# Layer-2 bank split between ScalarE and VectorE rebalanced, with the GpSimd sum chain and the closing schedule re-placed

A Trainium2 kernel in raw Bass, reviewed for correctness before it was run.

## The reference

~~~python
import numpy as np
import jax
import jax.numpy as jnp
def _softmax(x, axis=-1):
    return jax.nn.softmax(x, axis=axis)
def _gelu(x):
    return jax.nn.gelu(x, approximate=True)
def _silu(x):
    return jax.nn.silu(x)
def _sigmoid(x):
    return jax.nn.sigmoid(x)
def _layernorm(x, axis=-1, eps=1e-05):
    m = jnp.mean(x, axis=axis, keepdims=True)
    v = jnp.var(x, axis=axis, keepdims=True)
    return (x - m) / jnp.sqrt(v + eps)
def _scatter_add(tgt, idx, src, axis=0):
    return tgt.at[idx].add(src)
def _segment_sum(src, seg, n):
    return jax.ops.segment_sum(src, seg, n)
kernel_name = 'mk_dlrm_tower_d1_rec_r8_13831d'
def setup_inputs(seed: int=0):
    np.random.seed(seed)
    _w = jnp.asarray
    def _rec_inputs():
        import jax
        import jax.numpy as jnp
        _tk = jax.random.key(seed)
        dense_ctx = jax.random.normal(jax.random.fold_in(_tk, 190), (512, 16), jnp.float32)
        ids = jnp.stack([jax.random.randint(jax.random.fold_in(_tk, 200 + f), (512,), 0, v, jnp.int32) for f, v in enumerate([125000, 12500, 12500, 1000, 1250, 1000, 1000, 1250, 125000, 1250, 1000, 1250, 12500, 1000, 1250, 12500, 1250, 1250, 125000, 1250, 125000, 1250, 125000, 12500, 12500, 125000, 1000, 1250, 125000, 1250, 12500, 125000, 1250, 125000, 1250, 125000, 125000, 125000, 1250])], axis=1)
        tbl_0 = 0.05 * jax.random.normal(jax.random.fold_in(_tk, 500 + 0), (125000, 16), jnp.float32)
        tbl_1 = 0.05 * jax.random.normal(jax.random.fold_in(_tk, 500 + 1), (12500, 16), jnp.float32)
        tbl_2 = 0.05 * jax.random.normal(jax.random.fold_in(_tk, 500 + 2), (12500, 16), jnp.float32)
        tbl_3 = 0.05 * jax.random.normal(jax.random.fold_in(_tk, 500 + 3), (1000, 16), jnp.float32)
        tbl_4 = 0.05 * jax.random.normal(jax.random.fold_in(_tk, 500 + 4), (1250, 16), jnp.float32)
        tbl_5 = 0.05 * jax.random.normal(jax.random.fold_in(_tk, 500 + 5), (1000, 16), jnp.float32)
        tbl_6 = 0.05 * jax.random.normal(jax.random.fold_in(_tk, 500 + 6), (1000, 16), jnp.float32)
        tbl_7 = 0.05 * jax.random.normal(jax.random.fold_in(_tk, 500 + 7), (1250, 16), jnp.float32)
        tbl_8 = 0.05 * jax.random.normal(jax.random.fold_in(_tk, 500 + 8), (125000, 16), jnp.float32)
        tbl_9 = 0.05 * jax.random.normal(jax.random.fold_in(_tk, 500 + 9), (1250, 16), jnp.float32)
        tbl_10 = 0.05 * jax.random.normal(jax.random.fold_in(_tk, 500 + 10), (1000, 16), jnp.float32)
        tbl_11 = 0.05 * jax.random.normal(jax.random.fold_in(_tk, 500 + 11), (1250, 16), jnp.float32)
        tbl_12 = 0.05 * jax.random.normal(jax.random.fold_in(_tk, 500 + 12), (12500, 16), jnp.float32)
        tbl_13 = 0.05 * jax.random.normal(jax.random.fold_in(_tk, 500 + 13), (1000, 16), jnp.float32)
        tbl_14 = 0.05 * jax.random.normal(jax.random.fold_in(_tk, 500 + 14), (1250, 16), jnp.float32)
        tbl_15 = 0.05 * jax.random.normal(jax.random.fold_in(_tk, 500 + 15), (12500, 16), jnp.float32)
        tbl_16 = 0.05 * jax.random.normal(jax.random.fold_in(_tk, 500 + 16), (1250, 16), jnp.float32)
        tbl_17 = 0.05 * jax.random.normal(jax.random.fold_in(_tk, 500 + 17), (1250, 16), jnp.float32)
        tbl_18 = 0.05 * jax.random.normal(jax.random.fold_in(_tk, 500 + 18), (125000, 16), jnp.float32)
        tbl_19 = 0.05 * jax.random.normal(jax.random.fold_in(_tk, 500 + 19), (1250, 16), jnp.float32)
        tbl_20 = 0.05 * jax.random.normal(jax.random.fold_in(_tk, 500 + 20), (125000, 16), jnp.float32)
        tbl_21 = 0.05 * jax.random.normal(jax.random.fold_in(_tk, 500 + 21), (1250, 16), jnp.float32)
        tbl_22 = 0.05 * jax.random.normal(jax.random.fold_in(_tk, 500 + 22), (125000, 16), jnp.float32)
        tbl_23 = 0.05 * jax.random.normal(jax.random.fold_in(_tk, 500 + 23), (12500, 16), jnp.float32)
        tbl_24 = 0.05 * jax.random.normal(jax.random.fold_in(_tk, 500 + 24), (12500, 16), jnp.float32)
        tbl_25 = 0.05 * jax.random.normal(jax.random.fold_in(_tk, 500 + 25), (125000, 16), jnp.float32)
        tbl_26 = 0.05 * jax.random.normal(jax.random.fold_in(_tk, 500 + 26), (1000, 16), jnp.float32)
        tbl_27 = 0.05 * jax.random.normal(jax.random.fold_in(_tk, 500 + 27), (1250, 16), jnp.float32)
        tbl_28 = 0.05 * jax.random.normal(jax.random.fold_in(_tk, 500 + 28), (125000, 16), jnp.float32)
        tbl_29 = 0.05 * jax.random.normal(jax.random.fold_in(_tk, 500 + 29), (1250, 16), jnp.float32)
        tbl_30 = 0.05 * jax.random.normal(jax.random.fold_in(_tk, 500 + 30), (12500, 16), jnp.float32)
        tbl_31 = 0.05 * jax.random.normal(jax.random.fold_in(_tk, 500 + 31), (125000, 16), jnp.float32)
        tbl_32 = 0.05 * jax.random.normal(jax.random.fold_in(_tk, 500 + 32), (1250, 16), jnp.float32)
        tbl_33 = 0.05 * jax.random.normal(jax.random.fold_in(_tk, 500 + 33), (125000, 16), jnp.float32)
        tbl_34 = 0.05 * jax.random.normal(jax.random.fold_in(_tk, 500 + 34), (1250, 16), jnp.float32)
        tbl_35 = 0.05 * jax.random.normal(jax.random.fold_in(_tk, 500 + 35), (125000, 16), jnp.float32)
        tbl_36 = 0.05 * jax.random.normal(jax.random.fold_in(_tk, 500 + 36), (125000, 16), jnp.float32)
        tbl_37 = 0.05 * jax.random.normal(jax.random.fold_in(_tk, 500 + 37), (125000, 16), jnp.float32)
        tbl_38 = 0.05 * jax.random.normal(jax.random.fold_in(_tk, 500 + 38), (1250, 16), jnp.float32)
        _rk = jax.random.fold_in(_tk, 7)
        W_top1 = 0.05 * jax.random.normal(jax.random.fold_in(_tk, 801), (400, 512), jnp.float32)
        W_top2 = 0.0441942 * jax.random.normal(jax.random.fold_in(_tk, 802), (512, 256), jnp.float32)
        W_top3 = 0.0625 * jax.random.normal(jax.random.fold_in(_tk, 803), (256, 1), jnp.float32)
        b_top1 = jnp.zeros((512,), jnp.float32)
        b_top2 = jnp.zeros((256,), jnp.float32)
        return (dense_ctx, ids, tbl_0, tbl_1, tbl_2, tbl_3, tbl_4, tbl_5, tbl_6, tbl_7, tbl_8, tbl_9, tbl_10, tbl_11, tbl_12, tbl_13, tbl_14, tbl_15, tbl_16, tbl_17, tbl_18, tbl_19, tbl_20, tbl_21, tbl_22, tbl_23, tbl_24, tbl_25, tbl_26, tbl_27, tbl_28, tbl_29, tbl_30, tbl_31, tbl_32, tbl_33, tbl_34, tbl_35, tbl_36, tbl_37, tbl_38, W_top1, b_top1, W_top2, b_top2, W_top3)
    dense_ctx, ids, tbl_0, tbl_1, tbl_2, tbl_3, tbl_4, tbl_5, tbl_6, tbl_7, tbl_8, tbl_9, tbl_10, tbl_11, tbl_12, tbl_13, tbl_14, tbl_15, tbl_16, tbl_17, tbl_18, tbl_19, tbl_20, tbl_21, tbl_22, tbl_23, tbl_24, tbl_25, tbl_26, tbl_27, tbl_28, tbl_29, tbl_30, tbl_31, tbl_32, tbl_33, tbl_34, tbl_35, tbl_36, tbl_37, tbl_38, W_top1, b_top1, W_top2, b_top2, W_top3 = _rec_inputs()
    def _L0_rec_setup():
        import jax, jax.numpy as jnp
        import numpy as np
        B, F0, D = (256, 39, 16)
        CROSS = [128, 128, 128]
        key = jax.random.key(seed)
        k0, k1, k2, k3 = jax.random.split(key, 4)
        inputs = jax.random.normal(k0, (B, F0, D), dtype=jnp.float32)
        f0 = jax.random.normal(k1, (F0 * F0, CROSS[0]), dtype=jnp.float32) * 0.05
        f1 = jax.random.normal(k2, (CROSS[0] * F0, CROSS[1]), dtype=jnp.float32) * 0.05
        f2 = jax.random.normal(k3, (CROSS[1] * F0, CROSS[2]), dtype=jnp.float32) * 0.05
        return {'inputs': inputs, 'f0': f0, 'f1': f1, 'f2': f2}
    _L0_rec_all = _L0_rec_setup()
    _L0_rec_in = {k: v for k, v in _L0_rec_all.items() if k in ('f0', 'f1', 'f2')}
    del _L0_rec_all
    return {'dense_ctx': dense_ctx, 'ids': ids, 'tbl_0': tbl_0, 'tbl_1': tbl_1, 'tbl_2': tbl_2, 'tbl_3': tbl_3, 'tbl_4': tbl_4, 'tbl_5': tbl_5, 'tbl_6': tbl_6, 'tbl_7': tbl_7, 'tbl_8': tbl_8, 'tbl_9': tbl_9, 'tbl_10': tbl_10, 'tbl_11': tbl_11, 'tbl_12': tbl_12, 'tbl_13': tbl_13, 'tbl_14': tbl_14, 'tbl_15': tbl_15, 'tbl_16': tbl_16, 'tbl_17': tbl_17, 'tbl_18': tbl_18, 'tbl_19': tbl_19, 'tbl_20': tbl_20, 'tbl_21': tbl_21, 'tbl_22': tbl_22, 'tbl_23': tbl_23, 'tbl_24': tbl_24, 'tbl_25': tbl_25, 'tbl_26': tbl_26, 'tbl_27': tbl_27, 'tbl_28': tbl_28, 'tbl_29': tbl_29, 'tbl_30': tbl_30, 'tbl_31': tbl_31, 'tbl_32': tbl_32, 'tbl_33': tbl_33, 'tbl_34': tbl_34, 'tbl_35': tbl_35, 'tbl_36': tbl_36, 'tbl_37': tbl_37, 'tbl_38': tbl_38, 'W_top1': W_top1, 'b_top1': b_top1, 'W_top2': W_top2, 'b_top2': b_top2, 'W_top3': W_top3, 'L0_rec_f0': _L0_rec_in['f0'], 'L0_rec_f1': _L0_rec_in['f1'], 'L0_rec_f2': _L0_rec_in['f2']}
def reference(dense_ctx, ids, tbl_0, tbl_1, tbl_2, tbl_3, tbl_4, tbl_5, tbl_6, tbl_7, tbl_8, tbl_9, tbl_10, tbl_11, tbl_12, tbl_13, tbl_14, tbl_15, tbl_16, tbl_17, tbl_18, tbl_19, tbl_20, tbl_21, tbl_22, tbl_23, tbl_24, tbl_25, tbl_26, tbl_27, tbl_28, tbl_29, tbl_30, tbl_31, tbl_32, tbl_33, tbl_34, tbl_35, tbl_36, tbl_37, tbl_38, W_top1, b_top1, W_top2, b_top2, W_top3, L0_rec_f0, L0_rec_f1, L0_rec_f2):
    import jax
    import jax.numpy as jnp
    def _L0_rec_ref(inputs, f0, f1, f2):
        import jax, jax.numpy as jnp
        import numpy as np
        B, F0, D = (256, 39, 16)
        CROSS = [128, 128, 128]
        filters = [f0, f1, f2]
        x0 = inputs
        xk = inputs
        outs = []
        for W in filters:
            b, f, d = x0.shape
            g = xk.shape[1]
            z = jnp.einsum('bfd,bgd->bfgd', x0, xk).reshape(b, f * g, d)
            cur = jnp.einsum('bpd,pm->bmd', z, W)
            outs.append(cur)
            xk = cur
        result = jnp.concatenate(outs, axis=1)
        return jnp.sum(result, axis=-1)
    e = jnp.stack([tbl_0[ids[:, 0]], tbl_1[ids[:, 1]], tbl_2[ids[:, 2]], tbl_3[ids[:, 3]], tbl_4[ids[:, 4]], tbl_5[ids[:, 5]], tbl_6[ids[:, 6]], tbl_7[ids[:, 7]], tbl_8[ids[:, 8]], tbl_9[ids[:, 9]], tbl_10[ids[:, 10]], tbl_11[ids[:, 11]], tbl_12[ids[:, 12]], tbl_13[ids[:, 13]], tbl_14[ids[:, 14]], tbl_15[ids[:, 15]], tbl_16[ids[:, 16]], tbl_17[ids[:, 17]], tbl_18[ids[:, 18]], tbl_19[ids[:, 19]], tbl_20[ids[:, 20]], tbl_21[ids[:, 21]], tbl_22[ids[:, 22]], tbl_23[ids[:, 23]], tbl_24[ids[:, 24]], tbl_25[ids[:, 25]], tbl_26[ids[:, 26]], tbl_27[ids[:, 27]], tbl_28[ids[:, 28]], tbl_29[ids[:, 29]], tbl_30[ids[:, 30]], tbl_31[ids[:, 31]], tbl_32[ids[:, 32]], tbl_33[ids[:, 33]], tbl_34[ids[:, 34]], tbl_35[ids[:, 35]], tbl_36[ids[:, 36]], tbl_37[ids[:, 37]], tbl_38[ids[:, 38]]], axis=1)
    z = _L0_rec_ref(e, L0_rec_f0, L0_rec_f1, L0_rec_f2)
    z = z.reshape(z.shape[0], -1)
    h = jnp.concatenate([z, dense_ctx], axis=1)
    h = jnp.maximum(h @ W_top1 + b_top1, 0.0)
    h = jnp.maximum(h @ W_top2 + b_top2, 0.0)
    y = h @ W_top3
    return y
_drawn_inputs = setup_inputs
def setup_inputs(seed=0):
    import zlib
    import numpy as np
    out = dict(_drawn_inputs(seed))
    spreads = {'b_top1': (0.0, 0.606), 'b_top2': (0.0, 0.277)}
    factors = {'tbl_0': 4.509,
     'tbl_1': 5.386,
     'tbl_2': 4.883,
     'tbl_3': 4.85,
     'tbl_4': 4.601,
     'tbl_5': 5.189,
     'tbl_6': 4.726,
     'tbl_7': 5.001,
     'tbl_8': 4.654,
     'tbl_9': 4.774,
     'tbl_10': 4.887,
     'tbl_11': 4.596,
     'tbl_12': 4.591,
     'tbl_13': 4.516,
     'tbl_14': 4.54,
     'tbl_15': 4.704,
     'tbl_16': 5.168,
     'tbl_17': 4.831,
     'tbl_18': 5.114,
     'tbl_19': 5.088,
     'tbl_20': 4.816,
     'tbl_21': 4.712,
     'tbl_22': 4.611,
     'tbl_23': 4.922,
     'tbl_24': 4.428,
     'tbl_25': 4.716,
     'tbl_26': 4.528,
     'tbl_27': 5.025,
     'tbl_28': 4.306,
     'tbl_29': 4.847,
     'tbl_30': 5.014,
     'tbl_31': 4.45,
     'tbl_32': 5.172,
     'tbl_33': 4.855,
     'tbl_34': 4.718,
     'tbl_35': 4.548,
     'tbl_36': 4.839,
     'tbl_37': 5.321,
     'tbl_38': 4.76,
     'L0_rec_f1': 5.068,
     'L0_rec_f2': 8.0}
    for name, (base, spread) in spreads.items():
        noise = np.random.default_rng([zlib.crc32(name.encode()), seed]).standard_normal(out[name].shape)
        drawn = base * np.exp(spread * noise) if base else spread * noise
        out[name] = jnp.asarray(drawn.astype(out[name].dtype))
    for name, factor in factors.items():
        out[name] = (out[name] * factor).astype(out[name].dtype)
    return out
~~~

## The kernel before

This version passed the check below.

~~~python
from contextlib import ExitStack
import concourse.bass as bass
from concourse import mybir
F32 = mybir.dt.float32
F32R = mybir.dt.float32r
I32 = mybir.dt.int32
ALU = mybir.AluOpType
ACT = mybir.ActivationFunctionType
AX = mybir.AxisListType
P = 128
F = 39
D = 16
B = 512
M = 128
TB = P // D
NT = B // TB
GT = 4
NG = NT // GT
BT = B // P
SHIFTS = (F + 1) // 2
EXT = F + SHIFTS - 1
JC = 3
KC = JC * F
NC1 = -(-SHIFTS // JC)
KLAST = SHIFTS * F - (NC1 - 1) * KC
BANK = 512
FB = BANK // M
NB = -(-F // FB)
RING = 4
ACT_BANKS = (1, 3, 5, 7, 8)
POOL_SUMS = 3
DVE_BANKS = tuple(b for b in range(NB) if b not in ACT_BANKS)
NA = len(ACT_BANKS)
DVE_ADDS = NA - POOL_SUMS + 1
FG = F + 1
L1_AHEAD = 2
DEPTH = L1_AHEAD * GT + 1
H1, H2 = 512, 256
NDENSE = 16
BATCH = NT // BT
GATHERS = 3
CHUNK_AT = {(0, 7): 0, (1, 1): 1, (1, 6): 2, (2, 1): 3, (2, 6): 4, (3, 1): 5, (3, 6): 6, (3, 9): 7}
PAIRS_EARLY = (None, 1, 3, 5)
PAIRS_LATE = (0, 2, 4, 6)
GRAM_AFTER = 9
COPY_CUR1 = 2
CLOSE_AFTER = ((0, 1), (2,), (3,), (4,), ())
def fields(b):
    return range(b * FB, min(F, (b + 1) * FB))
DVE_PER_TILE = sum(len(fields(b)) for b in DVE_BANKS)
def dve_products_through(b):
    return sum(len(fields(x)) for x in DVE_BANKS if x <= b)
def cin_tower(nc, ids, tables, w0a, w0b, f1, f2, dense_t, w_top1, b_top1, w_top2, b_top2, w_top3,
              consts, scratch, y):
    with ExitStack() as ctx:
        def sb(name, shape, dt=F32):
            return ctx.enter_context(nc.sbuf_tensor(name, shape, dt))
        def ps(name, shape):
            return ctx.enter_context(nc.psum_tensor(name, shape, F32))
        def sem(name):
            return ctx.enter_context(nc.semaphore(name))
        idx = sb("idx", [P, BT, F], I32)
        one = sb("one", [P, 1])
        idx_batch = sb("idx_batch", [P, F], I32)
        looked = sb("looked", [P, F, D])
        ext = sb("ext", [P, D, EXT])
        const_sb = sb("const_sb", [P, P + TB])
        identity = const_sb[:, 0:P]
        same_sample = const_sb[:, P:P + TB]
        ws = sb("ws", [KC, NC1, M])
        w1_hi = sb("w1_hi", [P, F * M], F32R)
        w1_lo = sb("w1_lo", [P, F * M], F32R)
        w2 = sb("w2", [P, F, M])
        wt3 = sb("wt3", [P, H2 // P])
        bt1 = sb("bt1", [P, H1 // P])
        bt2 = sb("bt2", [P, H2 // P])
        e_pairs = sb("e_pairs", [P, GT, EXT])
        e_tile = sb("e_tile", [P, GT, EXT])
        pair_prod = sb("pair_prod", [P, 2, GT, KC])
        z = sb("z", [KC, 2, GT * P])
        cur1 = sb("cur1", [P, GT * P])
        cur1_hi = sb("cur1_hi", [P, GT, P], F32R)
        cur1_lo = sb("cur1_lo", [P, GT, P], F32R)
        act_prod = sb("act_prod", [P, NA, BANK])
        act_sum = sb("act_sum", [P, BANK])
        pool_sum = sb("pool_sum", [P, 2, BANK])
        dve_acc = sb("dve_acc", [P, 2, FB, M])
        dve_fold = sb("dve_fold", [P, FB // 2, M])
        cur2 = sb("cur2", [P, 2, M])
        e_block = sb("e_block", [P, 2, FG, TB])
        gram = sb("gram", [P, FG, B])
        w1_raw = gram[:, 0:-(-F * M // B), :].rearrange("p a b -> p (a b)")[:, 0:F * M]
        z1 = sb("z1", [P, B])
        ws_b = gram[0:KC, 32:34, :].rearrange("p a b -> p (a b)")[:, 0:NC1 * M]
        wt1 = sb("wt1", [P, 3, H1])
        wt1_dense = sb("wt1_dense", [NDENSE, H1])
        wt2 = sb("wt2", [P, H1 // P, H2])
        dense = sb("dense", [NDENSE, B])
        h1 = act_prod[:, 0:H1 // P, :]
        h2 = dve_acc[:, :, :, :].rearrange("p c j m -> p c (j m)")
        z3 = act_sum
        y_sb = pool_sum[0:1, 0, :]
        l2 = [ps(f"l2_{r}", [P, BANK]) for r in range(RING)]
        xp = [ps(f"xp_{r}", [P, BANK]) for r in range(2)]
        l1 = ps("l1", [P, BANK])
        gm = ps("gm", [P, BANK])
        ids_in = sem("ids_in")
        consts_in = sem("consts_in")
        w0_in = sem("w0_in")
        w1_in = sem("w1_in")
        w2_in = sem("w2_in")
        top_in = sem("top_in")
        one_made = sem("one_made")
        idx_copied = sem("idx_copied")
        gathered = sem("gathered")
        ext_main = sem("ext_main")
        ext_made = sem("ext_made")
        scratch_written = sem("scratch_written")
        e_pairs_in = sem("e_pairs_in")
        e_tile_in = [sem(f"e_tile_in_{q}") for q in range(GT)]
        ws_made = sem("ws_made")
        w1_hi_made = sem("w1_hi_made")
        w1_lo_made = sem("w1_lo_made")
        block_ones = sem("block_ones")
        pairs_made = sem("pairs_made")
        transposed = sem("transposed")
        z_copied = sem("z_copied")
        layer1_chunks = sem("layer1_chunks")
        cur1_copied = sem("cur1_copied")
        z1_made = sem("z1_made")
        hi_made = sem("hi_made")
        lo_made = sem("lo_made")
        layer2_bank = sem("layer2_bank")
        act_products = sem("act_products")
        dve_products = sem("dve_products")
        pool_adds = sem("pool_adds")
        dve_adds = sem("dve_adds")
        dve_folds = sem("dve_folds")
        cur2_made = sem("cur2_made")
        block_made = sem("block_made")
        gram_done = sem("gram_done")
        gram_copied = sem("gram_copied")
        z3_done = sem("z3_done")
        z3_copied = sem("z3_copied")
        top1_done = sem("top1_done")
        h1_made = sem("h1_made")
        top2_done = sem("top2_done")
        h2_made = sem("h2_made")
        top3_done = sem("top3_done")
        y_copied = sem("y_copied")
        y_out = sem("y_out")
        block = ctx.enter_context(nc.Block())
        def wait(eng, s, value):
            if not (isinstance(value, int) and value <= 0):
                eng.wait_ge(s, value)
        def groups(eng, body):
            first, last = 1, NG - 3
            for i in range(first):
                body(i, lambda n: n < NT)
            with eng.Fori(first, last) as i:
                body(i, lambda n: True)
            for i in range(last, NG):
                body(i, lambda n: n < NT)
        def slots_before(group, c):
            return group * NC1 + (c - 1 if c >= 2 else -1 if c == 1 else 0)
        def chunk_shifts(c):
            return min(JC, SHIFTS - c * JC)
        def wait_then(eng, s, value):
            eng.wait_ge(ids_in, 16)
            wait(eng, s, value)
        def batches(eng, body):
            for m in range(BATCH):
                body(m, m, 0)
            with eng.Fori(1, BT - 1) as t:
                for s in range(BATCH):
                    body(t * BATCH + s, s, t)
            for m in range((BT - 1) * BATCH, NT + DEPTH):
                body(m, m % BATCH, BT - 1)
        scratch_rows = scratch.rearrange("b (d f) -> (b d) f", f=EXT)
        @block.sync
        def _(sp):
            sp.dma_start(idx[:, :, :], ids.rearrange("(t p) f -> p t f", p=P)).then_inc(ids_in, 16)
            sp.dma_start(w1_raw.rearrange("g (f h) -> g f h", h=M),
                         f1.rearrange("(f g) h -> g f h", g=M)).then_inc(w1_in, 16)
            sp.dma_start(w2[:, :, :], f2.rearrange("(f h) m -> h f m", h=M)).then_inc(w2_in, 16)
            def write_batch(t):
                wait_then(sp, ext_made, t + 1)
                sp.dma_start(scratch[bass.ds(t * P, P), :],
                             ext[:, :, :].rearrange("p d f -> p (d f)")).then_inc(scratch_written, 16)
            group_rows = scratch_rows.rearrange("(g t p) f -> g p t f", t=GT, p=P)
            def load_pairs(group):
                sp.dma_start(e_pairs[:, :, :], group_rows[bass.ds(group, 1), :, :, :]
                             .rearrange("a p t f -> (a p) t f")).then_inc(e_pairs_in, 16)
            def load_tile(n, q):
                sp.dma_start(e_tile[:, q, :], scratch_rows[bass.ds(n * P, P), :]).then_inc(e_tile_in[q], 16)
            def loads(m, s, batch):
                n = m - DEPTH
                if not isinstance(m, int) or 0 <= n < NT - GT:
                    wait_then(sp, cur2_made, n + 1)
                    load_tile(n + GT, (s - DEPTH) % GT)
                if s % GT == GT - 1 and (not isinstance(m, int) or m < NT - GT):
                    if s == BATCH - 1:
                        write_batch(batch + 1)
                        sp.wait_ge(scratch_written, 16 * (batch + 2))
                    group = batch * (BATCH // GT) + s // GT + 1
                    wait_then(sp, pairs_made, group * NC1)
                    load_pairs(group)
            write_batch(0)
            sp.wait_ge(scratch_written, 16)
            load_pairs(0)
            for n in range(GT):
                load_tile(n, n)
            batches(sp, loads)
            sp.wait_ge(y_copied, 1)
            sp.dma_start(y.rearrange("b o -> o b"), y_sb).then_inc(y_out, 16)
            sp.wait_ge(y_out, 16)
        @block.gpsimd
        def _(pool):
            pool.wait_ge(ids_in, 16)
            def take_indices(t):
                wait_then(pool, ext_made, t)
                nc.gpsimd.tensor_copy(idx_batch[:, :], idx[:, bass.ds(t, 1), :]
                                      .rearrange("p a f -> p (a f)")).then_inc(idx_copied, 1)
                pool.wait_ge(idx_copied, t + 1)
            def gather(f):
                nc.gpsimd.indirect_dma_start(
                    out=looked[:, f, :], out_offset=None, in_=tables[f],
                    in_offset=bass.IndirectOffsetOnAxis(ap=idx_batch[:, f:f + 1], axis=0),
                ).then_inc(gathered, 16)
            def extend(t):
                pool.wait_ge(gathered, (t + 1) * 16 * F)
                wait(pool, scratch_written, t * 16)
                for made, cols, n in ((ext_main, slice(0, F), F), (ext_made, slice(F, EXT), EXT - F)):
                    if made is ext_made:
                        pool.wait_ge(ext_main, t + 1)
                    nc.gpsimd.tensor_tensor(ext[:, :, cols], looked[:, 0:n, :].rearrange("p f d -> p d f"),
                                            one[:, :].unsqueeze(2).to_broadcast([P, D, n]),
                                            ALU.mult).then_inc(made, 1)
            def make_pairs(group, c):
                if c == 0:
                    pool.wait_ge(e_pairs_in, 16 * (group + 1))
                wait(pool, transposed, slots_before(group, c))
                kc = chunk_shifts(c)
                e = e_pairs[:, :, :]
                row = list(e.ap[0])
                nc.gpsimd.tensor_tensor(
                    pair_prod[:, c % 2, :, 0:kc * F].rearrange("p t (k f) -> p t k f", f=F),
                    bass.AP(e.tensor, e.offset, [row, [EXT, GT], [0, kc], [1, F]]),
                    bass.AP(e.tensor, e.offset + c * JC, [row, [EXT, GT], [1, kc], [1, F]]),
                    ALU.mult).then_inc(pairs_made, 1)
            def make_block(n, par, q, uses):
                pool.wait_ge(e_tile_in[q], 16 * uses)
                wait(pool, gram_done, n - 1)
                if isinstance(n, int) and n < 2:
                    pool.wait_ge(block_ones, 2)
                nc.gpsimd.tensor_tensor(
                    e_block[:, par, 0:F, :],
                    e_tile[:, q, 0:F].unsqueeze(2).to_broadcast([P, F, TB]),
                    same_sample.unsqueeze(1).to_broadcast([P, F, TB]),
                    ALU.mult).then_inc(block_made, 1)
            def sum_act(n, par, a):
                adds = POOL_SUMS - 1
                pool.wait_ge(act_products, n * NA + a + 2)
                wait(pool, pool_adds, n * adds + a)
                if a == adds - 1:
                    wait(pool, dve_adds, (n - 1) * DVE_ADDS)
                nc.gpsimd.tensor_tensor(pool_sum[:, par, :] if a == adds - 1 else act_sum[:, :],
                                        act_sum[:, :] if a else act_prod[:, 0, :],
                                        act_prod[:, a + 1, :], ALU.add).then_inc(pool_adds, 1)
            take_indices(0)
            nc.gpsimd.memset(one[:, :], 1.0).then_inc(one_made, 1)
            for f in range(F):
                gather(f)
            pool.wait_ge(one_made, 1)
            extend(0)
            def body(m, s, batch):
                n = m - DEPTH
                real = not isinstance(m, int)
                more = real or batch < BT - 1
                if more and s == 0:
                    take_indices(batch + 1)
                gathers = list(range(s * GATHERS, min(F, (s + 1) * GATHERS))) if more else []
                if more and s == BATCH - 2:
                    extend(batch + 1)
                if real or n >= 0:
                    uses = batch * (BATCH // GT) + (s - DEPTH) // GT + 1
                    if not real and m >= NT:
                        uses += BATCH // GT
                    par, q = (s - DEPTH) % 2, (s - DEPTH) % GT
                    make_block(n, par, q, uses)
                if gathers:
                    gather(gathers.pop(0))
                group = batch * (BATCH // GT) + s // GT
                if (real or m < NT) and PAIRS_EARLY[s % GT] is not None:
                    make_pairs(group, PAIRS_EARLY[s % GT])
                if real or n >= 0:
                    for a in range(POOL_SUMS - 1):
                        sum_act(n, par, a)
                        if gathers:
                            gather(gathers.pop(0))
                for f in gathers:
                    gather(f)
                if real or m < NT:
                    make_pairs(group, PAIRS_LATE[s % GT])
            batches(pool, body)
        @block.scalar
        def _(act):
            act.dma_start(const_sb[:, :], consts).then_inc(consts_in, 16)
            act.dma_start(ws[:, :, :], w0a).then_inc(w0_in, 16)
            act.dma_start(ws_b, w0b.rearrange("p c m -> p (c m)")).then_inc(w0_in, 16)
            act.dma_start(wt1[:, :, :], w_top1[0:3 * M, :].rearrange("(c p) n -> p c n", p=P)).then_inc(top_in, 16)
            act.dma_start(wt1_dense[:, :], w_top1[3 * M:, :]).then_inc(top_in, 16)
            act.dma_start(wt2[:, :, :], w_top2.rearrange("(c p) n -> p c n", p=P)).then_inc(top_in, 16)
            act.dma_start(dense[:, :], dense_t).then_inc(top_in, 16)
            act.dma_start(wt3[:, :], w_top3).then_inc(top_in, 16)
            act.dma_start(bt1[:, :], b_top1).then_inc(top_in, 16)
            act.dma_start(bt2[:, :], b_top2).then_inc(top_in, 16)
            act.wait_ge(w1_in, 16)
            nc.scalar.copy(w1_hi[:, :], w1_raw).then_inc(w1_hi_made, 1)
            def copy_z(group, c):
                wait(act, layer1_chunks, slots_before(group, c))
                act.wait_ge(transposed, group * NC1 + c + 1)
                k = chunk_shifts(c) * F
                nc.scalar.copy(z[0:k, c % 2, :], xp[c % 2][0:k, :]).then_inc(z_copied, 1)
            def copy_cur1(group):
                act.wait_ge(layer1_chunks, (group + 1) * NC1)
                wait(act, lo_made, GT * group)
                wait(act, z1_made, group)
                nc.scalar.copy(cur1[:, :], l1[:, :]).then_inc(cur1_copied, 1)
            for c in range(NC1):
                copy_z(0, c)
            copy_cur1(0)
            def copy_gram(n):
                act.wait_ge(gram_done, n + 1)
                if isinstance(n, int) and n == 0:
                    act.wait_ge(w1_lo_made, 1)
                nc.scalar.copy(gram[:, :, bass.ds(n * TB, TB)],
                               gm[:, 0:FG * TB].rearrange("p (f b) -> p f b", b=TB)).then_inc(gram_copied, 1)
            def body(i, there):
                for q in range(GT):
                    n = i * GT + q
                    act.wait_ge(e_tile_in[q], 16 * (i + 1))
                    first = isinstance(n, int) and n == 0
                    second_group = list(range(NC1)) if first else []
                    for r, b in enumerate(ACT_BANKS):
                        while second_group and second_group[0] < b:
                            copy_z(1, second_group.pop(0))
                        act.wait_ge(layer2_bank, n * NB + b + 1)
                        if r < POOL_SUMS:
                            wait(act, pool_adds, (n - 1) * (POOL_SUMS - 1) + max(r, 1))
                        else:
                            wait(act, dve_adds, (n - 1) * DVE_ADDS + r - POOL_SUMS + 1)
                        for j, f in enumerate(fields(b)):
                            last = nc.scalar.activation(act_prod[:, r, j * M:(j + 1) * M],
                                                        l2[(q * NB + b) % RING][:, j * M:(j + 1) * M],
                                                        ACT.Copy, scale=e_tile[:, q, f:f + 1])
                        last.then_inc(act_products, 1)
                        if r == (NA - 1 if first else COPY_CUR1) and q == 0 and there(n + GT):
                            copy_cur1(i + 1)
                        for at, c in CHUNK_AT.items():
                            if (c < NC1 and at[0] == q and (r == 0 or at[1] > ACT_BANKS[r - 1])
                                    and at[1] <= b and there(n + L1_AHEAD * GT)):
                                copy_z(i + L1_AHEAD, c)
                    if not (isinstance(n, int) and n == 0):
                        copy_gram(n - 1)
            groups(act, body)
            copy_gram(NT - 1)
            act.wait_ge(z3_done, 1)
            nc.scalar.copy(z3[:, :], gm[:, :]).then_inc(z3_copied, 1)
            for c in range(H1 // P):
                act.wait_ge(top1_done, c + 1)
                nc.scalar.activation(h1[:, c, :], l2[c][:, :], ACT.Relu, bias=bt1[:, c:c + 1]).then_inc(h1_made, 1)
            for c in range(H2 // P):
                act.wait_ge(top2_done, c + 1)
                nc.scalar.activation(h2[:, c, :], xp[c][:, :], ACT.Relu, bias=bt2[:, c:c + 1]).then_inc(h2_made, 1)
            act.wait_ge(top3_done, 1)
            nc.scalar.copy(y_sb, l1[0:1, :]).then_inc(y_copied, 1)
        @block.vector
        def _(dve):
            dve.wait_ge(w0_in, 32)
            nc.vector.tensor_tensor(ws[:, :, :].rearrange("p c m -> p (c m)"),
                                    ws[:, :, :].rearrange("p c m -> p (c m)"), ws_b,
                                    ALU.add).then_inc(ws_made, 1)
            dve.wait_ge(consts_in, 16)
            for par in range(2):
                nc.vector.tensor_copy(e_block[:, par, F, :], same_sample).then_inc(block_ones, 1)
            dve.wait_ge(w1_hi_made, 1)
            nc.vector.tensor_tensor(w1_lo[:, :], w1_raw, w1_hi[:, :].bitcast(F32),
                                    ALU.subtract).then_inc(w1_lo_made, 1)
            def split_hi(n, q, group):
                dve.wait_ge(cur1_copied, group + 1)
                wait(dve, layer2_bank, (n - GT + 1) * NB)
                nc.vector.tensor_copy(cur1_hi[:, q, :], cur1[:, q * P:(q + 1) * P]).then_inc(hi_made, 1)
            def split_lo(n, q):
                dve.wait_ge(hi_made, n + 1)
                nc.vector.tensor_tensor(cur1_lo[:, q, :], cur1[:, q * P:(q + 1) * P],
                                        cur1_hi[:, q, :].bitcast(F32), ALU.subtract).then_inc(lo_made, 1)
            def sum_cur1(group):
                nc.vector.tensor_reduce(z1[:, bass.ts(group, GT * TB)],
                                        cur1[:, :].rearrange("p (b d) -> p b d", d=D),
                                        AX.X, ALU.add).then_inc(z1_made, 1)
            for n in range(GT - 1):
                split_hi(n, n, 0)
                split_lo(n, n)
            sum_cur1(0)
            def add_banks(n, par, r, share):
                if r == 0:
                    dve.wait_ge(dve_products, (n + 1) * DVE_PER_TILE)
                else:
                    dve.wait_ge(dve_adds, n * DVE_ADDS + r)
                acc = dve_acc[:, par, :, :].rearrange("p j m -> p (j m)")
                nc.vector.tensor_tensor(acc, acc, share, ALU.add).then_inc(dve_adds, 1)
            def close(n, par, step):
                if step < NA - POOL_SUMS:
                    dve.wait_ge(act_products, n * NA + POOL_SUMS + step + 1)
                    add_banks(n, par, step, act_prod[:, POOL_SUMS + step, :])
                elif step == DVE_ADDS - 1:
                    dve.wait_ge(pool_adds, (n + 1) * (POOL_SUMS - 1))
                    add_banks(n, par, step, pool_sum[:, par, :])
                elif step == DVE_ADDS:
                    dve.wait_ge(dve_adds, (n + 1) * DVE_ADDS)
                    nc.vector.tensor_tensor(dve_fold[:, :, :], dve_acc[:, par, 0:FB // 2, :],
                                            dve_acc[:, par, FB // 2:FB, :], ALU.add).then_inc(dve_folds, 1)
                elif step == DVE_ADDS + 1:
                    dve.wait_ge(dve_folds, n + 1)
                    wait(dve, gram_done, n - 1)
                    nc.vector.tensor_tensor(cur2[:, par, :], dve_fold[:, 0, :], dve_fold[:, 1, :],
                                            ALU.add).then_inc(cur2_made, 1)
            def body(i, there):
                for q in range(GT):
                    n = i * GT + q
                    par = q % 2
                    dve.wait_ge(e_tile_in[q], 16 * (i + 1))
                    done = 0
                    for r, b in enumerate(DVE_BANKS):
                        dve.wait_ge(layer2_bank, n * NB + b + 1)
                        for j, f in enumerate(fields(b)):
                            acc = dve_acc[:, par, j, :]
                            part = l2[(q * NB + b) % RING][:, j * M:(j + 1) * M]
                            if r == 0:
                                nc.vector.tensor_scalar(acc, part, e_tile[:, q, f:f + 1], None,
                                                        ALU.mult).then_inc(dve_products, 1)
                            else:
                                dve.wait_ge(dve_products, n * DVE_PER_TILE + done - FB + 1)
                                nc.vector.scalar_tensor_tensor(acc, part, e_tile[:, q, f:f + 1], acc,
                                                               ALU.mult, ALU.add).then_inc(dve_products, 1)
                            done += 1
                        if not (isinstance(n, int) and n == 0):
                            for step in CLOSE_AFTER[r]:
                                close(n - 1, 1 - par, step)
                        if r == 1 and there(n + GT - 1):
                            split_hi(n + GT - 1, (q + GT - 1) % GT, i + (q + GT - 1) // GT)
                        if r == 2 and there(n + GT - 1):
                            split_lo(n + GT - 1, (q + GT - 1) % GT)
                        if r == 4 and q == 1 and there(n + GT):
                            sum_cur1(i + 1)
            groups(dve, body)
            for step in range(DVE_ADDS + 2):
                close(NT - 1, 1, step)
        @block.tensor
        def _(pe):
            def transpose(group, c):
                pe.wait_ge(pairs_made, group * NC1 + c + 1)
                wait(pe, z_copied, slots_before(group, c))
                k = chunk_shifts(c) * F
                for t in range(GT):
                    last = nc.tensor.transpose(xp[c % 2][0:k, t * P:(t + 1) * P],
                                               pair_prod[:, c % 2, t, 0:k], identity)
                last.then_inc(transposed, 1)
            def layer1(group, c):
                if c == 0:
                    wait(pe, cur1_copied, group)
                pe.wait_ge(z_copied, group * NC1 + c + 1)
                k = chunk_shifts(c) * F
                nc.tensor.matmul(l1[:, :], ws[0:k, c, :], z[0:k, c % 2, :], start=(c == 0),
                                 stop=(c == NC1 - 1)).then_inc(layer1_chunks, 1)
            def chunk_step(group, c):
                if c < NC1:
                    transpose(group, c)
                if c > 0:
                    layer1(group, c - 1)
            def gram_tile(n, par):
                pe.wait_ge(cur2_made, n + 1)
                pe.wait_ge(block_made, n + 1)
                wait(pe, gram_copied, n)
                nc.tensor.matmul(gm[:, 0:FG * TB], cur2[:, par, :],
                                 e_block[:, par, :, :].rearrange("p f b -> p (f b)"),
                                 start=True, stop=True).then_inc(gram_done, 1)
            def bank_is_free(n, b):
                dn, b = (0, b - RING) if b >= RING else (-1, b - RING + NB)
                if b in ACT_BANKS:
                    wait(pe, act_products, (n + dn) * NA + ACT_BANKS.index(b) + 1)
                else:
                    wait(pe, dve_products, (n + dn) * DVE_PER_TILE + dve_products_through(b))
            pe.wait_ge(consts_in, 16)
            pe.wait_ge(ws_made, 1)
            for c in range(NC1 + 1):
                chunk_step(0, c)
            pe.wait_ge(w1_lo_made, 1)
            def body(i, there):
                for q in range(GT):
                    n = i * GT + q
                    pe.wait_ge(lo_made, n + 1)
                    for b in range(NB):
                        bank = l2[(q * NB + b) % RING]
                        bank_is_free(n, b)
                        cols = slice(b * BANK, b * BANK + len(fields(b)) * M)
                        out = bank[:, 0:len(fields(b)) * M]
                        nc.tensor.matmul(out, cur1_hi[:, q, :], w1_lo[:, cols], start=True, stop=False)
                        nc.tensor.matmul(out, cur1_lo[:, q, :], w1_hi[:, cols], start=False, stop=False)
                        nc.tensor.matmul(out, cur1_hi[:, q, :], w1_hi[:, cols], start=False,
                                         stop=True).then_inc(layer2_bank, 1)
                        if b == GRAM_AFTER and not (isinstance(n, int) and n == 0):
                            gram_tile(n - 1, 1 - q % 2)
                        if isinstance(n, int) and n == 0 and b <= NC1:
                            chunk_step(1, b)
                        if (q, b) in CHUNK_AT and there(n + L1_AHEAD * GT):
                            chunk_step(i + L1_AHEAD, CHUNK_AT[q, b])
            groups(pe, body)
            gram_tile(NT - 1, 1)
            pe.wait_ge(w2_in, 16)
            pe.wait_ge(gram_copied, NT)
            for f in range(F):
                last = nc.tensor.matmul(gm[:, :], w2[:, f, :], gram[:, f, :], start=(f == 0), stop=(f == F - 1))
            last.then_inc(z3_done, 1)
            pe.wait_ge(top_in, 16 * 7)
            pe.wait_ge(z1_made, NG)
            for c in range(H1 // P):
                bank_is_free(NT, c)
                cols = slice(c * P, (c + 1) * P)
                nc.tensor.matmul(l2[c][:, :], wt1[:, 0, cols], z1[:, :], start=True, stop=False)
                nc.tensor.matmul(l2[c][:, :], wt1[:, 1, cols], gram[:, F, :], start=False, stop=False)
                nc.tensor.matmul(l2[c][:, :], wt1_dense[:, cols], dense[:, :], start=False, stop=False)
                if c == 0:
                    pe.wait_ge(z3_copied, 1)
                nc.tensor.matmul(l2[c][:, :], wt1[:, 2, cols], z3[:, :], start=False,
                                 stop=True).then_inc(top1_done, 1)
            for c in range(H2 // P):
                for k in range(H1 // P):
                    pe.wait_ge(h1_made, k + 1)
                    last = nc.tensor.matmul(xp[c][:, :], wt2[:, k, c * P:(c + 1) * P], h1[:, k, :],
                                            start=(k == 0), stop=(k == H1 // P - 1))
                last.then_inc(top2_done, 1)
            for c in range(H2 // P):
                pe.wait_ge(h2_made, c + 1)
                last = nc.tensor.matmul(l1[0:1, :], wt3[:, c:c + 1], h2[:, c, :], start=(c == 0),
                                        stop=(c == H2 // P - 1))
            last.then_inc(top3_done, 1)
def kernel(**inputs):
    import numpy as np
    import concourse.bacc as bacc
    from concourse.bass_utils import run_bass_kernel_spmd
    nc = bacc.Bacc("TRN2", target_bir_lowering=False, num_devices=1)
    arrays = {}
    def given(name, a):
        a = np.ascontiguousarray(a)
        arrays[name] = a
        return nc.dram_tensor(name, a.shape, mybir.dt.from_np(a.dtype), kind="ExternalInput").ap()
    f0 = np.asarray(inputs["L0_rec_f0"])
    c, j, f = np.meshgrid(np.arange(NC1), np.arange(JC), np.arange(F), indexing="ij")
    k = JC * c + j
    other = (f + k) % F
    padded = np.concatenate([f0, np.zeros((1, M), f0.dtype)])
    one = np.where(k < SHIFTS, f * F + other, F * F).reshape(NC1, KC).T
    two = np.where((k < SHIFTS) & (k > 0), other * F + f, F * F).reshape(NC1, KC).T
    consts = np.concatenate([np.eye(P, dtype=np.float32),
                             np.repeat(np.eye(TB, dtype=np.float32), D, axis=0)], axis=1)
    args = dict(
        ids=given("ids", inputs["ids"]),
        tables=[given(f"tbl_{t}", inputs[f"tbl_{t}"]) for t in range(F)],
        w0a=given("w0a", padded[one]),
        w0b=given("w0b", padded[two]),
        f1=given("f1", inputs["L0_rec_f1"]),
        f2=given("f2", inputs["L0_rec_f2"]),
        dense_t=given("dense_t", np.asarray(inputs["dense_ctx"]).T),
        w_top1=given("w_top1", inputs["W_top1"]),
        b_top1=given("b_top1", np.asarray(inputs["b_top1"]).reshape(H1 // P, P).T),
        w_top2=given("w_top2", inputs["W_top2"]),
        b_top2=given("b_top2", np.asarray(inputs["b_top2"]).reshape(H2 // P, P).T),
        w_top3=given("w_top3", np.asarray(inputs["W_top3"]).reshape(H2 // P, P).T),
        consts=given("consts", consts),
        scratch=nc.dram_tensor("scratch", (B, D * EXT), F32, kind="Internal").ap(),
        y=nc.dram_tensor("y", (B, 1), F32, kind="ExternalOutput").ap(),
    )
    cin_tower(nc, **args)
    r = run_bass_kernel_spmd(nc, [arrays], core_ids=[0])
    return r.results[0]["y"]
~~~

## The change

The change moves work off VectorE. ScalarE now scales six of the ten layer-2 PSUM banks instead of five, and VectorE keeps four. GpSimd sums four of the ScalarE products instead of three, so VectorE still makes three additions per tile. The cur1 copy, the steps that close the previous tile and the cur1 reduction move to new positions to suit the shorter VectorE loop.

~~~diff
--- before.py
+++ after.py
@@ -26,10 +26,10 @@
 BANK = 512
 FB = BANK // M
 NB = -(-F // FB)
 RING = 4
-ACT_BANKS = (1, 3, 5, 7, 8)
-POOL_SUMS = 3
+ACT_BANKS = (1, 2, 4, 5, 7, 8)
+POOL_SUMS = 4
 DVE_BANKS = tuple(b for b in range(NB) if b not in ACT_BANKS)
 NA = len(ACT_BANKS)
 DVE_ADDS = NA - POOL_SUMS + 1
 FG = F + 1
@@ -42,10 +42,10 @@
 CHUNK_AT = {(0, 7): 0, (1, 1): 1, (1, 6): 2, (2, 1): 3, (2, 6): 4, (3, 1): 5, (3, 6): 6, (3, 9): 7}
 PAIRS_EARLY = (None, 1, 3, 5)
 PAIRS_LATE = (0, 2, 4, 6)
 GRAM_AFTER = 9
-COPY_CUR1 = 2
-CLOSE_AFTER = ((0, 1), (2,), (3,), (4,), ())
+COPY_CUR1 = 4
+CLOSE_AFTER = ((0,1), (2,), (3,4), ())
 def fields(b):
     return range(b * FB, min(F, (b + 1) * FB))
 DVE_PER_TILE = sum(len(fields(b)) for b in DVE_BANKS)
 def dve_products_through(b):
@@ -451,9 +451,9 @@
                         if r == 1 and there(n + GT - 1):
                             split_hi(n + GT - 1, (q + GT - 1) % GT, i + (q + GT - 1) // GT)
                         if r == 2 and there(n + GT - 1):
                             split_lo(n + GT - 1, (q + GT - 1) % GT)
-                        if r == 4 and q == 1 and there(n + GT):
+                        if r == 3 and q == 1 and there(n + GT):
                             sum_cur1(i + 1)
             groups(dve, body)
             for step in range(DVE_ADDS + 2):
                 close(NT - 1, 1, step)
~~~

## The check

The check is the build for the chip, then a run in the instruction-level simulator with its race detector on. The run must end, and the outputs must be finite and agree with the reference within bounds. The ways it can end:

A. it passes
B. a data race: two accesses to the same memory (SBUF, PSUM or DRAM) that nothing orders, a PSUM bank conflict among them
C. a semaphore race: a wait that different increments can meet, or an increment or clear that is not ordered with a wait and can change what the wait sees
D. deadlock or hang: instructions wait on each other for ever, whether the build finds the cycle, the simulator stops, or the run times out
E. NaN or inf turns up in an output or on the way
F. wrong values: finite, but they differ from the reference by more than the check allows
G. a read of memory that was never written or still holds another tile's data, or an access out of bounds
H. the build refuses the kernel: no space, an operand or instruction that the hardware rules do not allow, or a check of the builder such as low-precision accumulation
I. the chip stops the program with an error

## The review, before the run

Derived constants: `NA` = 6, `DVE_BANKS` = (0, 3, 6, 9), `DVE_ADDS` = 6-4+1 = 3 as before, and `DVE_PER_TILE` = 4+4+4+3 = 15. `CLOSE_AFTER` has four entries for four DVE banks. Steps 0 to 4 each appear once and in order.

**SBUF space (least trusted).** `act_prod` grows by 2048 bytes per partition. Adding every `sb(...)` gives 212336 bytes, up from 210288. The Trainium skill's SBUF page puts usable space on trn2 at about 208 KiB, which is 212992 bytes. Rounding each tensor to 32 bytes adds 112 and rounding to 64 adds 400, so either fits. Rounding to 128 bytes adds about 1040 and would not fit. The margin is thin but positive.

**`act_prod` reuse.**
- Pool add a=0 reads slots 0 and 1, a=1 reads slot 2 and a=2 reads slot 3.
- ACT waits on `(n - 1) * (POOL_SUMS - 1) + max(r, 1)`, which asks for 1, 1, 2, 3 adds for r=0..3. This matches the readers.
- Slots 4 and 5 wait for `dve_adds` 1 and 2 of tile n-1, which are close steps 0 and 1. This also matches.
- At n=0 all of these values are zero or negative and are skipped.

**`act_sum` and `pool_sum`.** The a=1 add is now in place on `act_sum`. It waits for `pool_adds >= 3n+1`, so the previous add has landed. The a=2 add waits for `dve_adds >= 3(n-1)`, which means step 2 of tile n-2 has read the same parity of `pool_sum`.

**PSUM ring.** `bank_is_free` derives the previous user from the tuples. Banks 4..9 wait on banks 0..5 of the same tile (DVE, ACT, ACT, DVE, ACT, ACT). Banks 0..3 wait on banks 6..9 of tile n-1. For bank 3 the count is 15(n-1)+15. At n=0 all four values are at most 0. The tail's `bank_is_free(NT, c)` asks for 957 and 960 DVE products and 383 and 384 ACT products, all of which are reached.

**DVE accumulation.** The wait `n * DVE_PER_TILE + done - FB + 1` needs every earlier DVE bank to have four fields. Banks 0, 3 and 6 do, and the short bank 9 is last. Every ACT bank is full, so `act_prod` has no unwritten column.

**Closing.** Steps 3 and 4 now run back to back. Step 4 waits on `dve_folds`, so the fold has landed before `cur2` is formed and before `dve_acc` of that parity is rewritten. `cur2` is still made after bank 6 and before `gram_tile` at bank 9.

**`cur1`.** `copy_cur1(i+1)` follows ACT bank 7 of tile 4i and needs `lo_made >= 4(i+1)`. That comes from `split_lo` after DVE bank 6 of the same tile, which does not need ACT bank 7 of that tile. It also needs `z1_made >= i+1`, made one group earlier by the relocated `sum_cur1`. Consumers come later: PE at (1,1) and `split_hi` at q=1, r=1. `sum_cur1` at r=3 follows that `split_hi` wait.

**Chunk copies.** With the new tuple, entries at bank 1 go to r=0 and entries at 6 and 7 go to r=4, each exactly once. At q=0, `copy_cur1` precedes `copy_z(i+2, 0)`; neither needs the other's later result.

**Tile 0.** ACT order is c0, bank 1, c1, bank 2, c2, c3, bank 4, c4, bank 5, c5, c6, bank 7, `copy_z(2,0)`, bank 8, `copy_cur1(1)`. PE's layer-1 chunk c after bank c+1 needs copy c, which ACT reaches using only banks up to c. For example, c4 needs bank 4, T4 and L2, and PE needs it after bank 5. There is no cycle. Pool's first `sum_act(0)` comes after `make_pairs(2,0)`, which needs T6 after bank 6. Nothing in tile 0 waits for that sum.

**Pool, steady state.** Early pairs wait for transposes at bank 1 of the current tile or earlier. Late pairs follow all three sums, which need only ACT banks 1, 2, 4 and 5. The extra loop trip still issues each gather once.

**Tail reuse.** `h1` takes `act_prod` slots 0..3, all read before `cur2_made` reaches 64. `act_sum`, `pool_sum` and `dve_acc` are covered by the same chain.

**Numerics.** Only the fp32 summation order changes.

Chances: A 86%, B 3%, C 1%, D 4%, E 0.5%, F 1%, G 0.5%, H 4%, I 0%.

Forecast: A.

## The result

The version passed the check.

## An earlier try

An earlier version of this change read memory that it had not written, or went out of bounds:

~~~text
RuntimeError: Attempt to read data for sbuf tensor act_prod (id: 26) accessed memory that's partially uninitialized
~~~

From that version to this one:

~~~diff
--- before.py
+++ after.py
@@ -27,8 +27,8 @@
 FB = BANK // M
 NB = -(-F // FB)
 RING = 4
-ACT_BANKS = (0, 2, 4, 5, 7, 9)
-POOL_SUMS = 3
+ACT_BANKS = (1, 2, 4, 5, 7, 8)
+POOL_SUMS = 4
 DVE_BANKS = tuple(b for b in range(NB) if b not in ACT_BANKS)
 NA = len(ACT_BANKS)
 DVE_ADDS = NA - POOL_SUMS + 1
@@ -43,8 +43,8 @@
 PAIRS_EARLY = (None, 1, 3, 5)
 PAIRS_LATE = (0, 2, 4, 6)
 GRAM_AFTER = 9
-COPY_CUR1 = 3
-CLOSE_AFTER = ((0,1), (2,), (3,4,5), ())
+COPY_CUR1 = 4
+CLOSE_AFTER = ((0,1), (2,), (3,4), ())
 def fields(b):
     return range(b * FB, min(F, (b + 1) * FB))
 DVE_PER_TILE = sum(len(fields(b)) for b in DVE_BANKS)
~~~

## Which parts matter

Each of these was run through the same check:

- the change without its part at lines 30 to 31 (from `ACT_BANKS = (1, 3, 5, 7, 8)`) of the kernel before: was refused by the build ("IndexError: tuple index out of range /   line 378, in cin_tower: @block.vector /   line 457, in _: groups(dve, body)")
- the change without its part at lines 46 to 47 (from `COPY_CUR1 = 2`) of the kernel before: passed the check
- the change without its part at lines 455 to 455 (from `if r == 4 and q == 1 and there(n + GT):`) of the kernel before: deadlocked ("DeadlockException: Deadlock detected! / simulate(): machine quiescent with 6 timeline(s) still parked — deadlock: /   core 0 I-2277: parked on SemWait { wait: SyncWait { sync_type: semaphore, id: 126, ant_name: Some("z1_made"), wait_mode: sem_ge_reg, wait_value: None, wait_reg: Some("Activation_tmp_2209") }, receive_overhead_ns: 8 }")

## Why

**Which banks ScalarE takes.** `fields(b)` yields four fields for banks 0 to 8 and three (36, 37, 38) for bank 9. ScalarE writes `act_prod[:, r, j * M:(j + 1) * M]` for those fields only, while the readers take whole 512-column rows, such as `act_prod[:, POOL_SUMS + step, :]`. With (1, 2, 4, 5, 7, 8), every ScalarE bank is full, so all six rows are written completely.

The earlier try had bank 9 at r = 5. Row 5 then got 384 of its 512 columns, and close step 2 (3 + 2 = 5) read all of them. The error named `act_prod` as "partially uninitialized". It does not print the reading instruction, but row 5 is the only short row the code gives. Bank 9 now goes to VectorE, where it is the last bank and adds into the first three fields of an accumulator that bank 0 has filled.

**The cur1 reduction.** VectorE now has four banks, so r runs from 0 to 3 and `r == 4` can never hold. Without the edit to that line, only the initial `sum_cur1(0)` runs and `z1_made` stops at 1. `copy_cur1` has `wait(act, z1_made, group)`. Group 1, in the unrolled trip i = 0, is satisfied. Group 2, in the first `Fori` trip i = 1, needs 2.

In that variant VectorE's code has no later increment at all, so the wait never ends. The run without the part shows ScalarE parked on `z1_made` in a register wait, which fits the loop trip. With `r == 3`, each `sum_cur1(i + 1)` follows the `split_hi` at q = 1 that waits for the same copy of `cur1`.

**The tuple needs an entry for each VectorE bank.** `for step in CLOSE_AFTER[r]` indexes by VectorE bank. Keeping the old bank split leaves five VectorE banks against four entries, and the build stopped with "tuple index out of range".

**Where closing and copying happen.** The part at lines 46 to 47 is not needed for correctness: the run without it passed. The old tuple still gives steps (0, 1), (2,), (3,), (4,) for r = 0 to 3, so `cur2` comes after bank 9. PE issues bank 9's matmuls before `gram_tile`, so VectorE can reach that step first. With `COPY_CUR1 = 2`, ScalarE waits after bank 4 for a `split_lo` that VectorE issues after bank 6. Of ScalarE's banks in this tile, PE needs banks 1 and 2 free to issue bank 6, and ScalarE has already passed both.

**The GpSimd chain.** There are three adds per tile. Each waits with `wait(pool, pool_adds, n * adds + a)`, so the in-place add on `act_sum` follows the previous add, and the next tile's first add follows this tile's last read. Row reuse asks for `(n - 1) * (POOL_SUMS - 1) + max(r, 1)`, that is 1, 1, 2 and 3 adds, which matches the readers. An index too low by one would let ScalarE overwrite a row before its read (not run).

**SBUF.** The declared tensors total 212336 bytes per partition, against about 208 KiB. The final version built. The earlier try, with the same six rows, also got past the build to its read error.

The evidence does not settle whether the new split is faster. It does not show which of the other five parked timelines in the deadlock waited on what.

## On a chip

Nothing shown ran on a chip. The Trainium skill's "VectorE: DVE Perf Modes" page reports a trn2 fault in which dense completion increments from one engine can deadlock another; the code increments `dve_products` once per field and `act_products` once per bank beside the other engines' counts, and the simulator run does not settle that risk.

## The review in hindsight

The forecast was right. The step that decided it is under DVE accumulation: "Every ACT bank is full, so `act_prod` has no unwritten column." That is the condition the earlier try broke by giving bank 9 to ScalarE.

Two other steps bear on the runs with a part left out. The review counted that `CLOSE_AFTER` has four entries for four VectorE banks, which the refused build turns on. It also traced `z1_made >= i+1` back to the relocated `sum_cur1`, which the deadlock turns on.

The place it trusted least, SBUF space, was a fair choice. Its byte total is correct and the margin is only about 500 bytes before any padding. The code printed does not settle the allocator's rounding, so the small chance kept for a refused build was reasonable until the run.

## What to carry to other kernels

When work units move between engines, check which unit is short and whether its new consumer reads the full row; here the three-field bank decided between a pass and an uninitialised read. When a loop loses a trip, search for every condition and table keyed on the trip index: a dead `r == 4` removed a semaphore's only further increments and hung another engine, and, with the old bank split kept, a table one entry too short stopped the build. Then separate edits that keep counts right from edits that only move work; the run without the new closing schedule shows the latter can be optional.
